# A change to a kernel

A Trainium2 kernel in raw Bass for eight cores. Each change is traced through the code before it is run; then its result is given, and at the end why.

## The inputs

The reference program's inputs, by name, type and shape, before any split over the cores:

~~~text
L0_attn_x: float32 [4, 4096, 1024]
L0_attn_ln1_w: float32 [1024]
L0_attn_ln1_b: float32 [1024]
L0_attn_qkv_w: float32 [3072, 1024]
L0_attn_qkv_b: float32 [3072]
L0_attn_proj_w: float32 [1024, 1024]
L0_attn_proj_b: float32 [1024]
L0_attn_ln2_w: float32 [1024]
L0_attn_ln2_b: float32 [1024]
L0_attn_fc1_w: float32 [4096, 1024]
L0_attn_fc1_b: float32 [4096]
L0_attn_fc2_w: float32 [1024, 4096]
L0_attn_fc2_b: float32 [1024]
L0_ffn_w1: float32 [8, 1024, 512]
L0_ffn_b1: float32 [8, 512]
L0_ffn_w2: float32 [8, 512, 1024]
L0_ffn_b2: float32 [8, 1024]
L0_ffn_centroids: float32 [8, 1024]
L0_ffn_w_route: float32 [8, 1024]
L0_c: float32 [4, 1024]
L0_wmod: float32 [1024, 6144]
~~~

## The kernel

This version passes the check below. Parts that the changes do not touch are left out, as marked.

~~~python
import numpy as np
import ml_dtypes
import concourse.bass as bass
import concourse.mybir as mybir
from concourse.bass_utils import run_bass_kernel_spmd
F32 = mybir.dt.float32
BF16 = mybir.dt.bfloat16
U32 = mybir.dt.uint32
AF = mybir.ActivationFunctionType
ALU = mybir.AluOpType
AX = mybir.AxisListType
ts = bass.ts
D = 1024
TOK = 128
NT_OWN = 16
NT_EXT = 18
HEADS = 16
WIN = 384
DFF = 4096
NEXP = 8
DEXP = 512
EPS = 1e-5
NT_A = 10
CAP_A = 384
CAP_B = 256
FAR = 1e6
NT_ALL = NT_OWN + CAP_A // 128
LW = 10
# ... lines 29 to 35 left out
        self.base = 0
    def bump(self, k=1):
        self.n += k
        return (self, k)
# ... lines 40 to 47 left out
    def op(self, eng, fn, inc=None):
        if inc is None:
            self.on(eng, fn)
        else:
            sem, k = inc
            self.on(eng, lambda e, f=fn, s=sem.h, kk=k: f(e).then_inc(s, kk))
# ... lines 54 to 60 left out
        self.base = 0
        self.top = nbytes
        self.off = 0
    def alloc(self, name, shape, dtype):
        esz = 2 if dtype == BF16 else 4
        elems = int(np.prod(shape[1:]))
        off = (self.off + 31) & ~31
        assert off + elems * esz <= self.top, (
            f"SBUF arena overflow: {name} {elems * esz}B at {off}")
        c0 = off // esz
        self.off = off + elems * esz
        return self.views[dtype][0:shape[0], c0:c0 + elems]
    def again(self, a, dtype):
        esz = 2 if a.dtype == BF16 else 4
        to = 2 if dtype == BF16 else 4
        c0 = a.offset % a.ap[0][0]
        n = a.ap[1][1]
        return self.views[dtype][0:a.ap[0][1], c0 * esz // to:(c0 + n) * esz // to]
def build_program():
    nc = bass.Bass("TRN2", target_bir_lowering=False, detect_race_conditions=False)
    def din(name, shape, dtype=F32):
        return nc.dram_tensor(name, list(shape), dtype, kind="ExternalInput").ap()
# ... lines 83 to 100 left out
    b1_fm_in = din("b1_fm_in", [128, 32])
# ... lines 102 to 110 left out
    def scr(name, shape, dtype=F32):
        return nc.dram_tensor(name, list(shape), dtype, kind="Internal").ap()
    s_h = scr("s_h", [NT_OWN, TOK, D])
    s_x1 = scr("s_x1", [NT_OWN, TOK, D])
    s_s2 = scr("s_s2", [NT_OWN, TOK, D])
    s_modrow = scr("s_modrow", [1, 4 * D])
    s_w = scr("s_w", [32, TOK, 4 * D], BF16)
    s_h2 = scr("s_h2", [NT_OWN * TOK, D], BF16)
    s_l = [scr("s_la", [NEXP * CAP_A, LW], U32),
           scr("s_lb", [NEXP * CAP_B, LW], U32)]
    y_out = nc.dram_tensor("y", [NT_ALL * TOK, D], F32, kind="ExternalOutput").ap()
# ... lines 122 to 125 left out
    ident_bf = sb("ident_bf", [128, 128], BF16)
    ident32 = sb("ident32", [128, 128], F32)
    b2_bf = sb("b2_bf", [NEXP, D], BF16)
# ... lines 129 to 136 left out
    def rs(i):
        return repl[:, i * D:(i + 1) * D]
    A = Arena(nc, nc.sbuf_base, nc.sbuf_top)
# ... lines 140 to 143 left out
    def bf(i):
        if i < 4:
            return pairs_ps[i // 2].ap()[:, (i % 2) * 512:(i % 2) * 512 + 512]
        return banks[i - 4].ap()
    def bb(i):
        if i < 4:
            return pairs_ps[i // 2].bitcast(BF16).ap()[
                :, (i % 2) * 1024:(i % 2) * 1024 + 1024]
        return banks[i - 4].bitcast(BF16).ap()
    E = Emitter()
    sem_stack = []
    def _alloc_sem(name):
        cm = nc.semaphore(name)
        h = cm.__enter__()
        sem_stack.append(cm)
        return Sem(h)
# ... lines 160 to 167 left out
    def barrier():
        for eng in ENGS:
            E.op(eng, lambda e: e.drain(), inc=BAR.bump())
        tgt = BAR.n
        for eng in ENGS:
            E.wait(eng, BAR, tgt)
# ... lines 174 to 176 left out
    def need(eng, *toks):
        for tk in toks:
            if tk is None or had.get((eng, id(tk[0])), 0) >= tk[1]:
                continue
            had[(eng, id(tk[0]))] = tk[1]
            E.wait(eng, tk[0], tk[1])
    def run(eng, fn, *toks):
        need(eng, *toks)
        E.op(eng, fn, inc=ES[eng].bump())
        return (ES[eng], ES[eng].n)
    def quiet(eng, fn, *toks):
        need(eng, *toks)
        E.on(eng, fn)
    def move(eng, dst, src, sem, *toks):
        need(eng, *toks)
        E.op(eng, lambda e: e.dma_start(dst, src), inc=sem.bump(16))
        return (sem, sem.n)
    def mms(out, pairs, *toks):
        n = len(pairs)
        for i, (l, r) in enumerate(pairs):
            fn = (lambda e, l=l, r=r, i=i: e.matmul(
                out, l, r, start=(i == 0), stop=(i == n - 1)))
            if i < n - 1:
                quiet("tensor", fn, *(toks if i == 0 else ()))
        return run("tensor", fn, *(toks if n == 1 else ()))
    def transposes(dst, src, n, *toks):
        for c in range(n):
            fn = (lambda e, c=c: e.transpose(
                dst[:, ts(c, 128)], src[:, ts(c, 128)], ident_bf[:, :]))
            if c < n - 1:
                quiet("tensor", fn, *(toks if c == 0 else ()))
        return run("tensor", fn, *(toks if n == 1 else ()))
# ... lines 209 to 217 left out
    def v3(a, n):
        return a.rearrange("p (c w) -> p c w", c=n)
# ... lines 220 to 222 left out
    A.off = A.base
# ... lines 224 to 229 left out
    A.off = off_k
    wmod_a = A.alloc("wmod_a", [128, 8 * 2048], BF16)
    A.off = off_k2
# ... lines 233 to 239 left out
    A.off = off_h
# ... lines 241 to 243 left out
    A.off = off_p
# ... lines 245 to 272 left out
    wm3 = v3(wmod_a, 8)
# ... lines 274 to 281 left out
    T_cast = {}
    def narrow(i, sem):
# ... lines 284 to 289 left out
        T_cast[i] = move("gpsimd", v3(s_w[i], 4 if i % 2 else 8), src, sem)
    dsem = {n: _alloc_sem(f"d_{n}") for n in (
# ... lines 292 to 295 left out
    T_c = move("sync", cfm[:, :], c_fm[:, :], dsem["c"])
    T_ln1 = move("scalar", lnfm[:, :], ln1_fm[:, :], dsem["ln1"])
    T_qkbin = move("scalar", qkb[:, :], qkvb_fm[:, :], dsem["qkb"])
    T_id = move("scalar", ident_bf[:, :], ident_bf_in[:, :], dsem["id"])
    T_xl, T_a, T_hst, T_hrdy, T_tr = {}, {}, {}, {}, {}
    def load_x(e):
        T_xl[e] = move("sync", xr[e % 3][:, :], x_ext[ts(e, 128), :],
                       dsem[f"x{e % 3}"], T_a.get(e - 3), T_hst.get(e - 3))
    for e_ in range(3):
        load_x(e_)
    move("sync", wr_st[:, :], wroute_fm[:, :], dsem["cen"])
    T_cen = move("sync", cent[:, :], cent_in[:, :], dsem["cen"])
    T_ln2 = move("sync", lnfm2[:, :], ln2_fm[:, :], dsem["ln2"])
    T_fb = move("sync", fc1b_fm[:, :], fc1b_fm_in[:, :], dsem["fb"])
    T_i32 = move("sync", ident32[:, :], ident32_in[:, :], dsem["i32"])
    T_wm = [move("gpsimd", wm3[:, 2 * i:2 * i + 2, :],
                 wmod_s[:, 2 * i:2 * i + 2, 0:2048], dsem[f"wm{i}"])
# ... lines 313 to 315 left out
    for nm in ("K", "V", "Q"):
        T_w[nm] = move("gpsimd", wq3[:, :, COL[nm]:COL[nm] + 1024],
                       wqkv_s[:, :, COL[nm]:COL[nm] + 1024], dsem["w" + nm])
    T_wp = move("gpsimd", wp3, wproj_s, dsem["wP"])
    T_pb = move("gpsimd", projb_bf[0:1, :], projb_row[0:1, :], dsem["pb"])
    T_mk = move("gpsimd", mask_bf[0:1, :], maskrow[0:1, :], dsem["mk"])
    T_b2 = move("gpsimd", b2_bf[:, :], b2_in[:, :], dsem["b2"])
    T_mq, T_mld, T_mrow = {}, {}, {}
    wq4 = v3(wmod_q, 8)
    def load_mod(i):
        T_mld[i] = move("gpsimd", wq4, wmod_s[:, :, 2048 + 256 * i:2304 + 256 * i],
                        dsem["wq"], T_mq.get(i - 1))
    load_mod(0)
    for i in range(4):
        narrow(i, dsem[f"c{i}"])
# ... lines 331 to 337 left out
    for k in range(8):
        for n in range(4):
            fn = (lambda e, k=k, n=n: e.matmul(
# ... lines 341 to 369 left out
    def ln_parts(e):
        x = xr[e % 3]
        sx, sh = stx[e % 2], sth[e % 2]
# ... lines 373 to 384 left out
        def p4():
            if 1 <= e <= 16:
                T_hst[e] = move("sync", s_h[e - 1, :, :], x[:, :],
                                dsem[f"sh{e % 3}"], T_hrdy[e])
# ... lines 389 to 411 left out
    def qk_unit(g, kind, m):
        t0 = 4 * g
        nt = min(4, NT_EXT - t0)
        lo, hi = 0, nt
        if kind == "Q":
            lo, hi = max(1, t0) - t0, min(17, t0 + nt) - t0
# ... lines 418 to 421 left out
        tk = mms(bf(FB[i])[:, 0:n],
                 [(wq3[:, k, c:c + 128], aT3[g % 2][:, k, lo * 128:hi * 128])
                  for k in range(8)], fdone[i], T_ws[kind],
                 *[T_aT[t0 + j] for j in range(lo, hi)])
        def evac():
            ring, dst = (8, qT3) if kind == "Q" else (12, kT3)
            p0 = ((t0 + lo) % ring) * 128
            fdone[i] = run("scalar", lambda en: en.activation(
                dst[:, m, p0:p0 + n], bf(FB[i])[:, 0:n], AF.Identity,
                bias=qkb[:, c // 128:c // 128 + 1],
# ... lines 432 to 438 left out
        tk = mms(bf(FB[i])[:, :],
                 [(aT3[g % 2][:, k, ts(e % 4, 128)],
                   wq3[:, k, 2048 + n * 512:2048 + n * 512 + 512])
                  for k in range(8)], fdone[i], T_ws["V"], T_aT[e])
# ... lines 443 to 457 left out
    def s_pair(p):
        e, pl = pr(p)
        toks = [T_ex.get(p - 2), T_Q[(e // 4, pl)]]
# ... lines 461 to 468 left out
        for hh in range(2):
            r = slice(hh * 64, hh * 64 + 64)
            b = bf((p % 2) * 2 + hh)
            for j, a, n in runs_:
                last = (hh == 1 and j + n == 3 and masked is None)
                fn = (lambda en, r=r, b=b, j=j, a=a, n=n: en.matmul(
# ... lines 475 to 482 left out
        if masked is not None:
            for hh in range(2):
                b = bf((p % 2) * 2 + hh)
                fn = (lambda en, b=b: en.matmul(
# ... lines 487 to 493 left out
    def softmax_pair(p):
# ... lines 495 to 499 left out
        for hh in range(2):
            T_ex[p] = run("scalar", lambda en, hh=hh: en.activation(
                Pb[p % 2][:, hh * WIN:(hh + 1) * WIN],
                bf((p % 2) * 2 + hh)[:, 0:WIN], AF.Exp,
                bias=nmax[p % 2][:, hh:hh + 1],
# ... lines 505 to 511 left out
    def pv_pair(p):
        e, pl = pr(p)
        toks = [T_cp[p]] + [T_V[(e - 1 + j, pl // 4)] for j in range(3)]
        if pl % 4 == 0:
            toks.append(T_oe.get((p - 4) // 4))
        for hh in range(2):
            hd = 2 * pl + hh
            for j in range(3):
                fn = (lambda en, hh=hh, hd=hd, j=j: en.matmul(
# ... lines 521 to 547 left out
    def proj_unit(e, n):
# ... lines 549 to 551 left out
        tk = mms(bf(FB[i])[:, :],
                 [(aoT[e % 2][:, ts(k, 128)], wp3[:, k, ts(n, 512)])
                  for k in range(8)]
                 + [(ones_bf[0:1, 0:128], c1_bf[0:1, ts(n, 512)])],
                 fdone[i], T_aoT[e], T_wp, T_c1s["c1"])
        if n == 1:
            T_pj[e] = tk
        def evac():
# ... lines 560 to 562 left out
            if n == 1:
                T_x1st[t] = move("sync", s_x1[t, :, :], h2[t % 2][:, :],
                                 dsem[f"s1{t % 2}"], T_x1[t])
        return evac
    def load_h(t):
        T_h2l[t] = move("sync", h2[t % 2][:, :], s_h[t, :, :],
                        dsem[f"h{t % 2}"], T_hst[t + 1], T_x1st.get(t - 2),
# ... lines 570 to 609 left out
        tk = mms(bf(FB[i])[0:1, :],
                 [(vb_bf[:, k:k + 1], wp3[:, k, ts(n, 512)]) for k in range(8)]
                 + [(ones_bf[0:1, 0:1], projb_bf[0:1, ts(n, 512)])],
                 T_c1s["vb"], T_wp, T_pb, T_ones, fdone[i])
# ... lines 614 to 620 left out
    tk = run("scalar", lambda e: e.activation(
        cssq[0:8, :], cent[0:8, :], AF.Square, accum_out=css[0:8, 0:1]), T_cen)
    tk = run("gpsimd", lambda e: e.tensor_scalar(
        css[0:8, 1:2], css[0:8, 0:1], 1e-24, None, ALU.max), tk)
    tk = run("gpsimd", lambda e: e.tensor_tensor(
        css[0:8, 0:1], css[0:8, 1:2], nhalf[0:8, :], ALU.pow), tk, T_nhalf)
    T_cn = run("vector", lambda e: e.tensor_scalar(
        cnorm_bf[0:8, :], cent[0:8, :], css[0:8, 0:1], None, ALU.mult), tk)
    def router_unit():
        i = fcnt[0] % 2
        fcnt[0] += 1
        for c in range(8):
            tk2 = run("tensor", lambda e, c=c: e.transpose(
# ... lines 634 to 640 left out
        tk = run("vector", lambda e: e.scalar_tensor_tensor(
            tmp, g, -1.0, g, ALU.mult, ALU.max), tok)
        tk = run("vector", lambda e: e.tensor_scalar(
            tmp, tmp, 0.25, None, ALU.max), tk)
        tk = run("vector", lambda e: e.tensor_scalar(
            g, g, 0.0, 2.0, ALU.is_ge, ALU.mult), tk)
        return run("vector", lambda e: e.scalar_tensor_tensor(
            g, g, -1.0, tmp, ALU.add, ALU.mult), tk)
    def mod_unit(i):
# ... lines 650 to 658 left out
        def evac():
            tk = fdone[fi] = run("scalar", lambda e: e.activation(
                g, bf(FB[fi])[0:1, 0:256], AF.Identity,
                bias=1.0 if j == 2 else 0.0), T_mq[i], T_mrow.get(i - 1))
            if j in (0, 3):
                tk = clamp(g, mrow[0:1, 256:512], tk)
            T_mrow[i] = move("sync", s_modrow[0:1, ts(i, 256)], g, dsem["mr"], tk)
# ... lines 666 to 669 left out
    for h in range(2):
        move("scalar", s_l[h][:, :], (spare_a, spare_b)[h][:, :], dsem["z"])
    def fill(k):
# ... lines 673 to 675 left out
        move("scalar", x, src, dsem["z"], T_z)
    off_a = A.off
    A.off = A.base
    wfc1_bf = A.alloc("wfc1_bf", [128, 8 * DFF], BF16)
    wfc2_bf = A.alloc("wfc2_bf", [128, 32 * D], BF16)
    x1r = [A.alloc(f"x1r{i}", [128, D], F32) for i in range(4)]
    zb = A.alloc("zb", [128, D], BF16)
    zT = [A.alloc(f"zT{i}", [128, 8 * 256], BF16) for i in range(2)]
    off_z = A.off
    lg_all = A.alloc("lg_all", [128, NT_OWN * 8], F32)
    mk_all = A.alloc("mk_all", [128, NT_OWN * 16], F32)
    vm_all = A.alloc("vm_all", [128, NT_OWN * 8], F32)
    idx_all = A.alloc("idx_all", [128, NT_OWN * 2], U32)
    macc = [A.alloc(f"macc{i}", [128, 8], BF16) for i in range(2)]
    base_c = A.alloc("base_c", [128, 16], F32)
    onesq = A.alloc("onesq", [128, 128], BF16)
    off_r = A.off
    xres = [A.alloc(f"xres{i}", [128, D], F32) for i in range(2)]
# ... lines 694 to 705 left out
    past = A.alloc("past", [128, 8], F32)
    prod = A.alloc("prod", [128, 16], F32)
    pick = A.alloc("pick", [128, 2], F32)
    garg = [A.alloc(f"garg{i}", [128, 16], F32) for i in range(2)]
# ... lines 710 to 715 stand in the diff
        + [f"x{i}" for i in range(4)] + [f"r{i}x" for i in range(2)]
        + [f"s{i}" for i in range(4)] + ["sh0", "sh1"]
        + [f"g{i}" for i in range(4)])}
    CAP = (CAP_A, CAP_B)
    bound = {}
    def set_bounds(e):
        for h in range(2):
            reg = e.alloc_register(f"bound{h}")
            e.reg_mov(reg, NEXP * CAP[h] - 1)
            bound[h] = e.snap(reg)
        reg = e.alloc_register("bound2")
        e.reg_mov(reg, NT_ALL * TOK - 1)
        bound[2] = e.snap(reg)
        reg = e.alloc_register("bound3")
        e.reg_mov(reg, NT_OWN * TOK - 1)
        bound[3] = e.snap(reg)
# ... lines 732 to 738 stand in the diff
        T_m1[t] = move("sync", x1r[t % 4][:, :], s_x1[t, :, :],
                       msem[f"x{t % 4}"], T_s2st.get(t - 4), T_u.get(t - 4),
                       *toks)
    def load_res(t):
        T_res[t] = move("sync", xres[t % 2][:, :], x_ext[ts(t + 1, 128), :],
# ... lines 744 to 750 stand in the diff
                     [(wf1[:, 8 * q + k, ts(m % 4, 128)], lnb2_bf[:, k:k + 1])
                      for k in range(8)], T_f1[q], T_lnb2, T_b1s.get(q - 1), tok)
        T_b1s[q] = run("vector", lambda e: e.tensor_tensor(
            fc1b_fm[:, 4 * q:4 * q + 4], bf(b)[:, 64 + 4 * q:68 + 4 * q],
# ... lines 755 to 759 left out
    def prep_parts(t, *toks):
        x, st, g = x1r[t % 4], stz[t % 4], t // 2
        tk = {}
        def p1():
            tk["s"] = ln_stats(x, st, T_m1[t])
            tk["r"] = ln_rstd(st, st[:, 14:15], tk["s"])
        def p2():
            T_zb[t] = run("vector", lambda en: en.tensor_scalar(
                zb[:, :], x[:, :], st[:, 12:13], st[:, 14:15],
# ... lines 769 to 777 stand in the diff
    def z_unit(t):
        i = fcnt[0] % 2
        fcnt[0] += 1
        T_zt[t] = transposes(bb(FB[i]), zb, 8, T_zb[t], fdone[i])
# ... lines 782 to 791 left out
    T_f1, T_f2 = {}, {}
    A.off = off_a
# ... lines 794 to 805 left out
    for p in range(0, NP + 6):
# ... lines 807 to 840 left out
        if p % 8 == 6 and p // 8 < 16:
            if p // 8 >= 4:
                narrow(p // 8, dsem[f"c{p // 8}"])
        if 113 <= p < 119:
            assert not queue and not lnq
            q = p - 113
            T_f1[q] = move("sync", wqkv_bf[:, ts(q, 4096)], s_w[2 * q],
                           dsem[f"f1{q}"], T_cast[2 * q], T_qkvdone)
# ... lines 849 to 857 left out
        if p == 128:
            for q in range(3):
                T_f2[q] = move("sync", kT[:, ts(q, 4096)], s_w[2 * q + 1],
                               msem[f"f2{q}"], T_cast[2 * q + 1], T_S[NP - 1])
# ... lines 862 to 879 left out
        if p < NP:
            t_pair(p)
        if 0 <= p - 1 < NP:
            pv_pair(p - 1)
# ... lines 884 to 889 stand in the diff
                           msem[f"f2{q}"], T_cast[2 * q + 1])
        if q == 3:
            T_row = [move("sync", rs(i), wide(j), msem[f"r{i}"])
                     for i, j in ((0, 2), (1, 1), (2, 0))]
            T_tri = move("sync", tri[:, :], tri_in[:, :], msem["tr"])
            T_ti = move("sync", ent[:, :], ent_in[:, :], msem["ti"])
            T_bc = move("sync", base_c[:, :], base_in[:, :], msem["bc"])
        if q in (3, 4):
            T_f1[q + 3] = move("sync", wfc1_bf[:, ts(q + 3, 4096)],
                               s_w[2 * q + 6], msem[f"f1{q + 3}"],
                               T_cast[2 * q + 6])
# ... lines 901 to 907 stand in the diff
        g, m = divmod(mu, 32)
        b = 2 + mu % 2
        T_mu1[mu] = mms(bf(b)[:, 0:256],
                        [(wf1[:, m // 4 * 8 + k, ts(m % 4, 128)], zT3[g % 2][:, k, :])
                         for k in range(8)], T_ge.get(mu - 2),
                        T_zTe[2 * g], T_zTe[2 * g + 1], T_w1s[m // 4])
        T_ge[mu] = run("scalar", lambda e: e.activation(
            tT[mu % 4][:, :], bf(b)[:, 0:256], AF.Gelu,
            bias=fc1b_fm[:, m:m + 1]), T_mu1[mu], T_2.get(mu - 4),
# ... lines 917 to 935 left out
    def take_out(g):
        for lt in range(2):
            t = 2 * g + lt
            for n in range(2):
                T_pa[(t, n)] = run("vector", lambda e, lt=lt, n=n, t=t:
                                   e.tensor_tensor(
                                       x1r[t % 4][:, ts(n, 512)],
                                       bf(4 + 2 * lt + n)[:, :],
                                       x1r[t % 4][:, ts(n, 512)], ALU.add),
                                   T_2o[t], T_zb[t])
    def out_parts(t):
# ... lines 947 to 957 stand in the diff
                             msem[f"s{t % 4}"], T_s2[t])
            if t + 2 < NT_OWN:
                load_res(t + 2)
        def p3():
            tk["s"] = ln_stats(y, st, T_s2[t])
            tk["r"] = ln_rstd(st, st[:, 14:15], tk["s"])
        def p4():
            T_u[t] = run("vector", lambda e: e.scalar_tensor_tensor(
                rs(3), y[:, :], st[:, 12:13], rs(0), ALU.subtract, ALU.mult),
                tk["s"], T_row[0])
        def p5():
            T_h2[t] = run("vector", lambda e: e.scalar_tensor_tensor(
                hb[:, :], rs(3), st[:, 14:15], rs(1), ALU.mult, ALU.add),
                T_u[t], tk["r"], T_row[1], T_h2st.get(t - 2),
                T_h2t.get(t - 2), T_sq.get(t - 2))
            T_h2st[t] = move("sync", s_h2[ts(t, 128), :], hb[:, :],
                             msem[f"sh{t % 2}"], T_h2[t])
            if t + 4 < NT_OWN:
                load_x1(t + 4)
        return [p1, p2, p3, p4, p5]
    def route_parts(t):
        hb, rn, h = h2b[t % 2], rin[t % 2], 0 if t < NT_A else 1
        lg = lg_all[:, ts(t, 8)]
        vm = vm_all[:, ts(t, 8)]
        mk = mk_all[:, ts(t, 16)]
        ga = garg[t % 2]
        tk = {}
        def p1():
# ... lines 986 to 994 stand in the diff
            tk["rn"] = run("gpsimd", lambda e: e.tensor_tensor(
                rn[:, 2:3], rn[:, 1:2], nhalf[:, :], ALU.pow), tk["x"], T_nhalf)
        def p3():
            T_lg[t] = mms(bf(1)[:, 0:16],
# ... lines 999 to 1032 left out
        def p6():
# ... lines 1034 to 1053 left out
                ALU.max), tk["s"])
            tk["g1"] = run("vector", lambda e: e.tensor_scalar(
                ent32[:, t * LW + 2:(t + 1) * LW], ga[:, 0:8], 0.5, 0.5, ALU.mult,
                ALU.add), tk["th"], T_ti)
            T_sc2[t] = []
            for j in range(2):
                need("gpsimd", T_idx[t], tk["g1"])
                sem = msem[f"g{2 * (t % 2) + j}"]
                E.op("gpsimd", lambda e, j=j: e.indirect_dma_start(
                    s_l[h][:, :], bass.IndirectOffsetOnAxis(
                        ap=idx_all[:, 2 * t + j:2 * t + j + 1], axis=0),
                    ent[:, ts(t, LW)], None, bounds_check=bound[h],
# ... lines 1066 to 1071 stand in the diff
            fold(mu // 4 + 1)
        if mu < 256:
            fc1(mu)
        if mu >= 2:
            fc2(mu - 2)
# ... lines 1077 to 1264 stand in the diff
    E.streams = {e: [] for e in ENGS}
    barrier()
    A.off = off_e
    hrow = [A.alloc(f"hrow{i}", [128, D], BF16) for i in range(2)]
# ... lines 1269 to 1273 left out
    gx = [A.alloc(f"gx{i}", [128, 8 * NT_OWN], F32) for i in range(2)]
    gs = A.alloc("gs", [128, 2 * NT_OWN], F32)
    gTb = A.alloc("gTb", [8, NT_OWN * TOK], BF16)
    assert A.off <= off_z
# ... lines 1278 to 1284 stand in the diff
        return bass.AP(a.tensor, a.offset, [[a.ap[0][0], 128], [a.ap[1][0], 16],
                                            [0, 8]])
    va = vm_all[:, :]
    v0 = bass.AP(va.tensor, va.offset, [[va.ap[0][0], 128], [8, 16]])
    v1 = bass.AP(va.tensor, va.offset + 1, [[va.ap[0][0], 128], [8, 16]])
    l3, x3, m3 = v3(lg_all, 16), v3(gx[0], 16), v3(gx[1], 16)
    tk = run("vector", lambda e: e.tensor_tensor(x3, l3, over(v0), ALU.subtract))
    tk = run("scalar", lambda e: e.activation(gx[0][:, :], gx[0][:, :], AF.Exp),
             tk)
    tk2 = run("vector", lambda e: e.tensor_tensor(m3, l3, over(v1), ALU.is_ge))
    tk = run("vector", lambda e: e.tensor_tensor(
        gx[0][:, :], gx[0][:, :], gx[1][:, :], ALU.mult), tk, tk2)
    tk = run("vector", lambda e: e.reduce_sum(gs[:, 0:16], x3, axis=AX.X), tk)
    tk = run("vector", lambda e: e.reciprocal(gs[:, 16:32], gs[:, 0:16]), tk)
# ... lines 1299 to 1302 left out
        tk = run("tensor", lambda e, t=t: e.transpose(
            bf(0)[0:8, 0:128], gx[0][:, ts(t, 8)], ident32[:, :]), T_gd, prev,
            T_i32)
# ... lines 1306 to 1310 left out
    for t in range(NT_OWN):
        tk = move("sync", hrow[t % 2][:, :], s_h2[ts(t, 128), :], fsem[f"h{t % 2}"],
                  f_tt.get(t - 2))
        T_sd = move("sync", sd[:, :], s_s2[t, :, :], fsem["s"], f_ost.get(t - 1))
# ... lines 1315 to 1317 left out
        for ex in range(NEXP):
# ... lines 1319 to 1338 left out
            f_e[(t, ex)] = tk
        for nn in range(2):
            f_o[t] = run("tensor", lambda e, nn=nn, t=t: e.matmul(
                bf(4 + nn)[:, :], gTb[0:8, ts(t, 128)], b2_bf[0:8, ts(nn, 512)],
# ... lines 1343 to 1349 stand in the diff
        f_ost[t] = move("sync", y_out[ts(t, 128), :], yd[:, :], fsem["o"], tk)
    need("sync", f_ost[NT_OWN - 1])
    general = E.streams
    E.streams = usual
# ... lines 1354 to 1360 stand in the diff
            with e.If_ne(reg, 0):
                for f in general[eng]:
                    f(e)
        E.on(eng, fn)
    for eng in ENGS:
        last_part(eng)
    return finalize()
def _stage_inputs(inputs):
    f32 = np.float32
    def spare(n, cap):
        out = np.zeros((n, LW), np.uint32)
        out[:, 0] = np.arange(n) % (NT_OWN * TOK)
        out[:, 1] = NT_OWN * TOK + np.arange(n) % cap
        return out
    ent = np.zeros((128, 16, LW), np.uint32)
    ent[:, :, 0:2] = (np.arange(128)[:, None] + 128 * np.arange(16))[:, :, None]
    x = np.asarray(inputs["L0_attn_x"], f32)
    c = np.asarray(inputs["L0_c"], f32)
    shared = {
# ... lines 1380 to 1455 left out
~~~

## The check

Each version is built for the chip and then run in the instruction-level simulator with its race detector on. The run must end, and the outputs must be finite and agree with the reference within bounds. A version can fail by a data race, a semaphore race, a deadlock, NaN or inf, wrong values, a read of memory that it has not written, or a refusal by the build. The simulator fills memory that was never written with NaN and refuses most reads of bytes that still belong to an earlier tile.

## Change 1, to the kernel above

~~~diff
--- before.py
+++ after.py
@@ -710,6 +710,29 @@
     wf1 = v3(wfc1_bf, 64)
     wf2 = v3(wfc2_bf, 32)
     zT3 = [v3(z, 8) for z in zT]
+    lst = [A.alloc("lst0", [128, 8 * 3 * LW], U32),
+           A.alloc("lst1", [128, 8 * 2 * LW], U32)]
+    lst32 = [A.again(l, F32) for l in lst]
+    sel_bf = A.alloc("sel_bf", [8, 8 * 128], BF16)
+    b1fm = A.alloc("b1fm", [128, 32], F32)
+    nsel = A.alloc("nsel", [128, 32], F32)
+    cnt = A.alloc("cnt", [128, 16], F32)
+    bad = A.alloc("bad", [128, 4], F32)
+    bad_bf = A.alloc("bad_bf", [128, 1], BF16)
+    flag = A.alloc("flag", [1, 1], U32)
+    hT = A.alloc("hT", [128, 4 * CAP_A], BF16)
+    A.off = A.base + 2 * 65536
+    off_e = A.off
+    xs = [A.again(x1r[0], BF16)[:, 0:D], A.again(x1r[0], BF16)[:, D:2 * D],
+          A.again(x1r[1], BF16)[:, 0:D], A.again(x1r[1], BF16)[:, D:2 * D],
+          zT[1][:, 0:D], zT[1][:, D:2 * D]]
+    A.off += 4 * 4096
+    xT = A.alloc("xT", [128, 8 * CAP_A], BF16)
+    yo = [xres[0], xres[1], x1r[2], x1r[3], rs(3)]
+    w13 = v3(wfc1_bf, 64)
+    w23 = v3(wfc2_bf, 32)
+    xT3 = v3(xT, 8)
+    hT3 = v3(hT, 4)
     msem = {n: _alloc_sem(f"m_{n}") for n in (
         [f"f1{i}" for i in range(8)] + [f"f2{i}" for i in range(8)]
         + [f"c{i}" for i in range(16, 32)] + ["f2b", "tr", "bc", "ti", "r0", "r1", "r2"]
@@ -732,7 +755,7 @@
     E.on("gpsimd", set_bounds)
     def wide(j):
         return bass.AP(s_modrow.tensor, j * D, [[0, 128], [1, D]])
-    T_m1, T_res, T_s2, T_s2st, T_u, T_h2 = {}, {}, {}, {}, {}, {}
+    T_s2m, T_m1, T_res, T_s2, T_s2st, T_u, T_h2 = {}, {}, {}, {}, {}, {}, {}
     T_h2st, T_sc2, T_h2t, T_h2e, T_sq, T_lg = {}, {}, {}, {}, {}, {}
     T_lgd, T_pos, T_posd, T_msk, T_idx, T_macc = {}, {}, {}, {}, {}, {}
     def load_x1(t, *toks):
@@ -744,7 +767,7 @@
                         msem[f"r{t % 2}x"], T_s2.get(t - 2))
     T_zt, T_zTe, T_zb, T_mu1, T_ge, T_2, T_2o, T_pa = {}, {}, {}, {}, {}, {}, {}, {}
     T_w1s, T_b1s = {}, {}
-    bk0 = [None]
+    last = {0: None, 1: None}
     def fold(q, b=1, tok=None):
         for m in range(4 * q, 4 * q + 4):
             tk = mms(bf(b)[:, 64 + m:65 + m],
@@ -769,9 +792,9 @@
                 ALU.subtract, ALU.mult), tk["r"], tk["s"], T_zt.get(t - 1),
                 *toks)
         def p3():
-            T_zt[t] = transposes(bb(0), zb, 8, T_zb[t], bk0[0])
+            T_zt[t] = transposes(bb(0), zb, 8, T_zb[t], last[0])
         def p4():
-            bk0[0] = T_zTe[t] = run("vector", lambda en: en.tensor_copy(
+            last[0] = T_zTe[t] = run("vector", lambda en: en.tensor_copy(
                 zT3[g % 2][:, :, ts(t % 2, 128)], v3(bb(0), 8)),
                 T_zt[t], T_mu1.get((g - 1) * 32 - 1))
         return [p1, p2, p3, p4]
@@ -884,6 +907,10 @@
     for n in ("s10", "s11", "sh0", "sh1", "sh2", "mr", "z"):
         need("sync", (dsem[n], dsem[n].n))
     barrier()
+    esem = {n: _alloc_sem(f"e_{n}") for n in (
+        [f"w1{i}" for i in range(8)] + [f"w2{i}" for i in range(8)]
+        + ["b1", "gb", "la", "lb"] + [f"xs{i}" for i in range(6)]
+        + [f"yo{i}" for i in range(5)])}
     for q in range(8):
         if q not in T_f2:
             T_f2[q] = move("sync", wfc2_bf[:, ts(q, 4096)], s_w[2 * q + 1],
@@ -901,7 +928,13 @@
     for t in (0, 1):
         load_res(t)
     T_f2b = move("gpsimd", fc2b_bf[0:1, :], fc2b_row[0:1, :], msem["f2b"])
+    T_b1 = move("gpsimd", b1fm[:, :], b1_fm_in[:, :], esem["b1"])
     T_onesq = run("vector", lambda e: e.memset(onesq[:, :], 1.0))
+    for e_ in range(NEXP):
+        c = ident_bf[0:8, e_:e_ + 1]
+        T_sel = run("vector", lambda e, e_=e_, c=c: e.tensor_copy(
+            sel_bf[0:8, ts(e_, 128)],
+            bass.AP(c.tensor, c.offset, [[c.ap[0][0], 8], [0, 128]])), T_id)
     for i in range(2):
         T_macc[i] = run("vector", lambda e, i=i: e.memset(macc[i][:, :], 0.0))
     def fc1(mu):
@@ -947,11 +980,11 @@
         y, st, hb = x1r[t % 4], sty_[t % 2], h2b[t % 2]
         tk = {}
         def p1():
-            tk["a"] = run("vector", lambda e: e.tensor_tensor(
+            T_s2m[t] = run("vector", lambda e: e.tensor_tensor(
                 y[:, :], y[:, :], rs(2), ALU.mult), T_pa[(t, 1)], T_row[2])
         def p2():
             T_s2[t] = run("vector", lambda e: e.tensor_tensor(
-                y[:, :], y[:, :], xres[t % 2][:, :], ALU.add), tk["a"],
+                y[:, :], y[:, :], xres[t % 2][:, :], ALU.add), T_s2m[t],
                 T_res[t])
             move("sync", s_s2[t, :, :], y[:, :], msem[f"s{t % 4}"], T_s2[t])
             T_s2st[t] = move("sync", y_out[ts(t, 128), :], y[:, :],
@@ -986,9 +1019,9 @@
             T_sq[t] = run("scalar", lambda e: e.activation(
                 sqj[:, :], hb[:, :], AF.Square, accum_out=rn[:, 0:1]), T_h2[t],
                 T_sq.get(t - 1))
-            T_h2t[t] = transposes(bb(0), hb, 8, T_h2[t], bk0[0])
+            T_h2t[t] = transposes(bb(0), hb, 8, T_h2[t], last[0])
         def p2():
-            bk0[0] = T_h2e[t] = run("vector", lambda e: e.tensor_copy(
+            last[0] = T_h2e[t] = run("vector", lambda e: e.tensor_copy(
                 h2T[:, :], bb(0)[:, :]), T_h2t[t], T_lg.get(t - 1))
             tk["x"] = run("gpsimd", lambda e: e.tensor_scalar(
                 rn[:, 1:2], rn[:, 0:1], 1e-24, None, ALU.max), T_sq[t])
@@ -1066,6 +1099,147 @@
                     oob_is_err=False), inc=sem.bump(16))
                 T_sc2[t].append((sem, sem.n))
         return [p1, p2, p3, p4, p5, p6]
+    NTL, W = (3, 2), 128
+    ITEMS = [(h, e) for h in range(2) for e in range(NEXP)]
+    NI = len(ITEMS)
+    TILES = [(i, j) for i, (h, e) in enumerate(ITEMS) for j in range(NTL[h])]
+    nxt = {i: [n for n, x in enumerate(TILES) if x[0] == i] for i in range(NI)}
+    first = {i: nxt[i][0] for i in range(NI)}
+    T_e1, T_e2, T_l = {}, {}, {}
+    T_xsl, T_xt, T_xe, X_f1, T_g, X_f2, T_fv, T_add = (
+        {}, {}, {}, {}, {}, {}, {}, {})
+    GB = rs(2)
+    T_gb = []
+    two = [False]
+    def load_expert(i):
+        T_e1[i] = move("sync", wfc1_bf[:, ts(i, 4096)], s_w[16 + 2 * i],
+                       esem[f"w1{i}"], T_cast[16 + 2 * i], T_mu1[227 + 4 * i])
+        T_e2[i] = move("sync", wfc2_bf[:, ts(i, 4096)], s_w[17 + 2 * i],
+                       esem[f"w2{i}"], T_cast[17 + 2 * i], T_2[227 + 4 * i],
+                       T_2o.get(NT_OWN - 1) if i == 7 else None)
+    def load_list(h):
+        lo, hi = (0, NT_A) if h == 0 else (NT_A, NT_OWN)
+        sc = [tk for t in range(max(lo, hi - 2), hi) for tk in T_sc2[t]]
+        T_l[h] = move("sync", v3(lst[h], 8),
+                      s_l[h].rearrange("(e p j) c -> p e (j c)", e=8, j=NTL[h]),
+                      esem[("la", "lb")[h]], *sc)
+    def entry(n):
+        i, j = TILES[n]
+        h, ex = ITEMS[i]
+        return h, ex, (ex * NTL[h] + j) * LW, W
+    def load_xs(n):
+        h, ex, c, w = entry(n)
+        hi = (NT_A, NT_OWN)[h]
+        need("gpsimd", T_l[h], T_xt.get(n - 6), T_h2st[hi - 2], T_h2st[hi - 1])
+        if n < 4:
+            need("gpsimd", T_u[12 + n // 2], T_s2st[12 + n // 2])
+        elif n < 6:
+            need("gpsimd", T_mu1[255])
+        sem = esem[f"xs{n % 6}"]
+        E.op("gpsimd", lambda e: e.indirect_dma_start(
+            xs[n % 6][0:w, :], None, s_h2[:, :], bass.IndirectOffsetOnAxis(
+                ap=lst[h][0:w, c:c + 1], axis=0),
+            bounds_check=bound[3], oob_is_err=True), inc=sem.bump(16))
+        T_xsl[n] = (sem, sem.n)
+    def turn(n):
+        i, j = TILES[n]
+        h, ex, c, w = entry(n)
+        def one(k):
+            bk = n % 2 if two[0] else 0
+            b = bb(bk)
+            fn = (lambda e: e.transpose(
+                b[:, k * w:(k + 1) * w], xs[n % 6][0:w, ts(k, 128)],
+                ident_bf[0:w, 0:w]))
+            if k < 7:
+                quiet("tensor", fn, T_xsl[n], last[bk], T_id)
+                return
+            T_xt[n] = run("tensor", fn)
+            last[bk] = T_xe[n] = run("scalar", lambda e: e.activation(
+                xT3[:, :, ts(j, w)], v3(b[:, 0:8 * w], 8), AF.Copy), T_xt[n],
+                X_f1.get((i - 1, 3)), T_mu1[223], T_zt[NT_OWN - 1])
+            if 6 <= n + 6 < len(TILES):
+                load_xs(n + 6)
+        fs = [lambda k=k: one(k) for k in range(8)]
+        return fs if two[0] else fs + [lambda: None] * 3
+    def first_mm(i, m):
+        h, ex = ITEMS[i]
+        w, nt = CAP[h], NTL[h]
+        u = 4 * i + m
+        X_f1[(i, m)] = mms(bf(2 + u % 2)[:, 0:w],
+                           [(w13[:, ex * 8 + k, ts(m, 128)], xT3[:, k, 0:w])
+                            for k in range(8)],
+                           T_g.get(u - 2), T_e1[ex],
+                           T_ge[254 + u] if u < 2 else None,
+                           *[T_xe[first[i] + j] for j in range(nt)])
+        T_g[u] = run("scalar", lambda e: e.activation(
+            hT3[:, m, 0:w], bf(2 + u % 2)[:, 0:w], AF.Gelu,
+            bias=b1fm[:, 4 * ex + m:4 * ex + m + 1]), X_f1[(i, m)], T_b1,
+            X_f2.get(first[i] - 1))
+    def second_mm(n, deal):
+        i, j = TILES[n]
+        h, ex, c, w = entry(n)
+        b = 4 + 2 * (n % 2)
+        cg = c + 2 + ex
+        free = ((T_s2[14],), (T_s2[15],), (T_u.get(14), T_s2st[14]),
+                (T_u.get(15), T_s2st[15]), (T_h2.get(15),))[n] if n < 5 else (
+                    T_add[n - 5],)
+        for nn in range(2):
+            ml = [(hT3[:, m, ts(j, w)], w23[:, ex * 4 + m, ts(nn, 512)])
+                  for m in range(4)]
+            ml.append((sel_bf[0:8, ex * 128:ex * 128 + w],
+                       b2_bf[0:8, ts(nn, 512)]))
+            for m, (l, r) in enumerate(ml):
+                fn = (lambda e, nn=nn, l=l, r=r, m=m: e.matmul(
+                    bf(b + nn)[0:w, :], l, r, start=(m == 0), stop=(m == 4)))
+                toks = (T_fv.get(n - 2), T_g[4 * i + 3], T_e2[ex], T_sel, T_b2,
+                        T_pa[(14 + n, nn)] if n < 2 else None)
+                if m < 4:
+                    quiet("tensor", fn, *toks)
+                else:
+                    X_f2[n] = run("tensor", fn)
+                deal()
+            T_fv[n] = run("vector", lambda e, nn=nn: e.scalar_tensor_tensor(
+                yo[n % 5][0:w, ts(nn, 512)], bf(b + nn)[0:w, :],
+                lst32[h][0:w, cg:cg + 1], GB[0:w, ts(nn, 512)], ALU.mult,
+                ALU.mult), X_f2[n], T_l[h], T_gb[0], *free)
+        before = [T_add[k] for k in nxt.get(i - 1, ())]
+        hi = (NT_A, NT_OWN)[h]
+        need("gpsimd", T_fv[n], *before, *[T_s2st[t] for t in range(hi - 4, hi)])
+        sem = esem[f"yo{n % 5}"]
+        E.op("gpsimd", lambda e: e.indirect_dma_start(
+            y_out[:, :], bass.IndirectOffsetOnAxis(
+                ap=lst[h][0:w, c + 1:c + 2], axis=0),
+            yo[n % 5][0:w, :], None, bounds_check=bound[2], oob_is_err=True,
+            compute_op=ALU.add), inc=sem.bump(16))
+        T_add[n] = (sem, sem.n)
+    T_flag = []
+    def flagged():
+        tk = run("vector", lambda e: e.reduce_sum(nsel[:, :], v3(mk_all, 32),
+                                                  axis=AX.X))
+        T_n = run("vector", lambda e: e.tensor_reduce(
+            bad[:, 0:1], nsel[:, :], AX.X, ALU.max), tk)
+        for h in range(2):
+            tk = run("tensor", lambda e, h=h: e.matmul(
+                bf(1)[:, ts(h, 8)], onesq[:, :], macc[h][:, :], start=True,
+                stop=True))
+        for h in range(2):
+            tk2 = run("vector", lambda e, h=h: e.tensor_scalar(
+                cnt[:, ts(h, 8)], bf(1)[:, ts(h, 8)], float(CAP[h]) - 1.0, None,
+                ALU.subtract), tk)
+        T_cnt = tk2
+        tk = run("vector", lambda e: e.tensor_reduce(
+            bad[:, 1:2], cnt[:, :], AX.X, ALU.max), tk2)
+        tk = run("vector", lambda e: e.tensor_reduce(
+            bad[:, 2:3], bad[:, 0:2], AX.X, ALU.max), tk, T_n)
+        tk = run("vector", lambda e: e.tensor_scalar(
+            bad_bf[:, :], bad[:, 2:3], 1.5, None, ALU.is_ge), tk)
+        tk = run("tensor", lambda e: e.matmul(
+            bf(1)[0:1, 16:17], bad_bf[:, :], onesq[:, 0:1], start=True, stop=True),
+            tk)
+        last[1] = run("vector", lambda e: e.tensor_copy(flag[0:1, :],
+                                                       bf(1)[0:1, 16:17]), tk)
+        T_flag.append(last[1])
+        two[0] = True
     chores = [f for t in (2, 3) for f in prep_parts(t)]
     for mu in range(256 + 2):
         if mu % 4 == 1 and mu // 4 < 7 and mu // 4 + 1 not in T_w1s:
@@ -1077,188 +1251,64 @@
             g, m = divmod(mu - 2, 32)
             if m == 31:
                 take_out(g)
-                for t in (2 * g, 2 * g + 1):
-                    chores += out_parts(t)
-                if g + 2 < 8:
-                    for t in (2 * g + 4, 2 * g + 5):
-                        chores += prep_parts(t)
-                for t in (2 * g, 2 * g + 1):
-                    chores += route_parts(t)
+                if g < 7:
+                    for t in (2 * g, 2 * g + 1):
+                        chores += out_parts(t)
+                    if g + 2 < 8:
+                        for t in (2 * g + 4, 2 * g + 5):
+                            chores += prep_parts(t)
+                    for t in (2 * g, 2 * g + 1):
+                        chores += route_parts(t)
+                if g == 6:
+                    chores[10:10] = [lambda: [load_xs(n) for n in range(3)]]
+                    chores += [lambda n=n: [f() for f in turn(n)]
+                               for n in range(3)]
         if mu % 12 == 6 and mu // 12 < 16:
             narrow(16 + mu // 12, msem[f"c{16 + mu // 12}"])
+        if mu == 222:
+            load_list(0)
+        if mu >= 232 and mu % 4 == 0:
+            load_expert((mu - 232) // 4)
         if chores and mu % 32 >= 2:
             chores.pop(0)()
-    esem = {n: _alloc_sem(f"e_{n}") for n in (
-        [f"w1{i}" for i in range(8)] + [f"w2{i}" for i in range(8)]
-        + ["b1", "gb", "la", "lb"] + [f"xs{i}" for i in range(8)]
-        + [f"yo{i}" for i in range(5)])}
-    T_e1, T_e2 = {}, {}
-    def load_expert(i):
-        T_e1[i] = move("sync", wfc1_bf[:, ts(i, 4096)], s_w[16 + 2 * i],
-                       esem[f"w1{i}"], T_cast[16 + 2 * i], T_mu1[255])
-        T_e2[i] = move("sync", wfc2_bf[:, ts(i, 4096)], s_w[17 + 2 * i],
-                       esem[f"w2{i}"], T_cast[17 + 2 * i], T_2o[NT_OWN - 1])
-    load_expert(0)
-    load_expert(1)
-    for i, f in enumerate(chores):
-        if i == 10:
-            for e_ in range(2, NEXP):
-                load_expert(e_)
-        f()
-    for n in ["sh0", "sh1"] + [f"s{i}" for i in range(4)]:
-        need("gpsimd", (msem[n], msem[n].n))
-    for n in [f"g{i}" for i in range(4)]:
-        need("gpsimd", (msem[n], msem[n].n))
-    barrier()
-    A.off = A.base
-    w1_bf = A.alloc("w1_bf", [128, NEXP * 8 * DEXP], BF16)
-    w2_bf = A.alloc("w2_bf", [128, NEXP * 4 * D], BF16)
-    off_e = A.off
-    xs = [A.alloc(f"xs{i}", [128, D], BF16) for i in range(8)]
-    xT = A.alloc("xT", [128, 8 * 512], BF16)
-    assert A.off <= off_z
-    A.off = off_r
-    hT = A.alloc("hT", [128, 4 * 512], BF16)
-    yo = [A.alloc(f"yo{i}", [128, D], F32) for i in range(5)]
-    off_f = A.off
-    sel_bf = A.alloc("sel_bf", [8, 8 * 128], BF16)
-    b1fm = A.alloc("b1fm", [128, 32], F32)
-    lst = [A.alloc("lst0", [128, 8 * 3 * LW], U32),
-           A.alloc("lst1", [128, 8 * 2 * LW], U32)]
-    lst32 = [A.again(l, F32) for l in lst]
-    nsel = A.alloc("nsel", [128, 32], F32)
-    cnt = A.alloc("cnt", [128, 16], F32)
-    bad = A.alloc("bad", [128, 4], F32)
-    bad_bf = A.alloc("bad_bf", [128, 1], BF16)
-    flag = A.alloc("flag", [1, 1], U32)
-    w13 = v3(w1_bf, 64)
-    w23 = v3(w2_bf, 32)
-    xT3 = v3(xT, 8)
-    hT3 = v3(hT, 4)
-    NTL, W = (3, 2), 128
-    ITEMS = [(h, e) for h in range(2) for e in range(NEXP)]
-    TILES = [(i, j) for i, (h, e) in enumerate(ITEMS) for j in range(NTL[h])]
-    first = {}
-    for n, (i, j) in enumerate(TILES):
-        first.setdefault(i, n)
-    T_xsl, T_xt, T_xe, T_f1, T_g, T_f2, T_fv, T_add = (
-        {}, {}, {}, {}, {}, {}, {}, {})
-    T_l = [move("scalar", v3(lst[h], 8),
-                s_l[h].rearrange("(e p j) c -> p e (j c)", e=8, j=NTL[h]),
-                esem[("la", "lb")[h]]) for h in range(2)]
-    def entry(n):
-        i, j = TILES[n]
-        h, ex = ITEMS[i]
-        return h, ex, (ex * NTL[h] + j) * LW, W
-    def load_xs(n):
-        h, ex, c, w = entry(n)
-        need("gpsimd", T_l[h], T_xt.get(n - 8))
-        sem = esem[f"xs{n % 8}"]
-        E.op("gpsimd", lambda e: e.indirect_dma_start(
-            xs[n % 8][0:w, :], None, s_h2[:, :], bass.IndirectOffsetOnAxis(
-                ap=lst[h][0:w, c:c + 1], axis=0),
-            bounds_check=bound[3], oob_is_err=True), inc=sem.bump(16))
-        T_xsl[n] = (sem, sem.n)
-    for n in range(3):
+    assert not chores
+    load_expert(7)
+    o, r = [out_parts(t) for t in (14, 15)], [route_parts(t) for t in (14, 15)]
+    for k in range(2):
+        o[0][k]()
+        o[1][k]()
+        if k == 0:
+            T_gb.append(move("scalar", GB, wide(3), esem["gb"], T_s2m[15]))
+    for n in range(3, 6):
         load_xs(n)
-    T_b1 = move("gpsimd", b1fm[:, :], b1_fm_in[:, :], esem["b1"])
-    T_gb = move("gpsimd", rs(0), wide(3), esem["gb"])
-    for n in range(3, 8):
-        load_xs(n)
-    for e_ in range(NEXP):
-        c = ident_bf[0:8, e_:e_ + 1]
-        T_sel = run("vector", lambda e, e_=e_, c=c: e.tensor_copy(
-            sel_bf[0:8, ts(e_, 128)],
-            bass.AP(c.tensor, c.offset, [[c.ap[0][0], 8], [0, 128]])))
-    tk = run("vector", lambda e: e.reduce_sum(nsel[:, :], v3(mk_all, 32),
-                                              axis=AX.X))
-    T_n = run("vector", lambda e: e.tensor_reduce(
-        bad[:, 0:1], nsel[:, :], AX.X, ALU.max), tk)
-    for h in range(2):
-        tk = run("tensor", lambda e, h=h: e.matmul(
-            bf(3)[:, ts(h, 8)], onesq[:, :], macc[h][:, :], start=True,
-            stop=True))
-    for h in range(2):
-        tk2 = run("vector", lambda e, h=h: e.tensor_scalar(
-            cnt[:, ts(h, 8)], bf(3)[:, ts(h, 8)], float(CAP[h]) - 1.0, None,
-            ALU.subtract), tk)
-    T_cnt = tk2
-    tk = run("vector", lambda e: e.tensor_reduce(
-        bad[:, 1:2], cnt[:, :], AX.X, ALU.max), tk2)
-    tk = run("vector", lambda e: e.tensor_reduce(
-        bad[:, 2:3], bad[:, 0:2], AX.X, ALU.max), tk, T_n)
-    tk = run("vector", lambda e: e.tensor_scalar(
-        bad_bf[:, :], bad[:, 2:3], 1.5, None, ALU.is_ge), tk)
-    tk = run("tensor", lambda e: e.matmul(
-        bf(3)[0:1, 16:17], bad_bf[:, :], onesq[:, 0:1], start=True, stop=True),
-        tk)
-    T_flag = run("vector", lambda e: e.tensor_copy(flag[0:1, :],
-                                                   bf(3)[0:1, 16:17]), tk)
-    def turn(n):
-        i, j = TILES[n]
-        h, ex, c, w = entry(n)
-        b = bb(n % 2)
-        for k in range(8):
-            fn = (lambda e, k=k: e.transpose(
-                b[:, k * w:(k + 1) * w], xs[n % 8][0:w, ts(k, 128)],
-                ident_bf[0:w, 0:w]))
-            if k < 7:
-                quiet("tensor", fn, T_xsl[n], T_xe.get(n - 2), T_id)
-        T_xt[n] = run("tensor", fn)
-        T_xe[n] = run("scalar", lambda e: e.activation(
-            xT3[:, :, ts(j, w)], v3(b[:, 0:8 * w], 8), AF.Copy), T_xt[n],
-            T_f1.get((i - 1, 3)))
-        if n + 8 < len(TILES):
-            load_xs(n + 8)
-    def first_mm(i, m):
-        h, ex = ITEMS[i]
-        w, nt = CAP[h], NTL[h]
-        u = 4 * i + m
-        T_f1[(i, m)] = mms(bf(2 + u % 2)[:, 0:w],
-                           [(w13[:, ex * 8 + k, ts(m, 128)], xT3[:, k, 0:w])
-                            for k in range(8)],
-                           T_g.get(u - 2), T_e1[ex], T_flag,
-                           *[T_xe[first[i] + j] for j in range(nt)])
-        T_g[u] = run("scalar", lambda e: e.activation(
-            hT3[:, m, 0:w], bf(2 + u % 2)[:, 0:w], AF.Gelu,
-            bias=b1fm[:, 4 * ex + m:4 * ex + m + 1]), T_f1[(i, m)], T_b1,
-            T_f2.get(first[i] - 1))
-    def second_mm(n):
-        i, j = TILES[n]
-        h, ex, c, w = entry(n)
-        b = 4 + 2 * (n % 2)
-        cg = c + 2 + ex
-        for nn in range(2):
-            T_f2[n] = mms(bf(b + nn)[0:w, :],
-                          [(hT3[:, m, ts(j, w)],
-                            w23[:, ex * 4 + m, ts(nn, 512)]) for m in range(4)]
-                          + [(sel_bf[0:8, ex * 128:ex * 128 + w],
-                              b2_bf[0:8, ts(nn, 512)])],
-                          T_fv.get(n - 2), T_g[4 * i + 3], T_e2[ex], T_sel)
-            T_fv[n] = run("vector", lambda e, nn=nn: e.scalar_tensor_tensor(
-                yo[n % 5][0:w, ts(nn, 512)], bf(b + nn)[0:w, :],
-                lst32[h][0:w, cg:cg + 1], rs(0)[0:w, ts(nn, 512)], ALU.mult,
-                ALU.mult), T_f2[n], T_add.get(n - 5), T_l[h], T_gb)
-        before = [T_add[k] for k in nxt.get(i - 1, ())]
-        need("gpsimd", T_fv[n], *before)
-        sem = esem[f"yo{n % 5}"]
-        E.op("gpsimd", lambda e: e.indirect_dma_start(
-            y_out[:, :], bass.IndirectOffsetOnAxis(
-                ap=lst[h][0:w, c + 1:c + 2], axis=0),
-            yo[n % 5][0:w, :], None, bounds_check=bound[2], oob_is_err=True,
-            compute_op=ALU.add), inc=sem.bump(16))
-        T_add[n] = (sem, sem.n)
-    NI = len(ITEMS)
-    nxt = {i: [n for n, x in enumerate(TILES) if x[0] == i] for i in range(NI)}
-    for n in nxt[0]:
-        turn(n)
+    o[0][2]()
+    o[1][2]()
+    late = [o[0][3], o[0][4], o[1][3], o[1][4], r[0][0], r[0][1], r[1][0], r[0][2],
+            r[1][1], r[0][3], r[0][4], r[0][5], r[1][2], r[1][3], r[1][4], r[1][5]]
+    def some(k=1):
+        for f in late[:k]:
+            f()
+        del late[:k]
     for i in range(NI):
+        if i == 4:
+            assert not late
+            load_list(1)
+            flagged()
         for m in range(4):
             first_mm(i, m)
-        for n in nxt.get(i + 1, ()):
-            turn(n)
+            if i:
+                some()
+        fs = [f for n in nxt.get(i + 1, ()) for f in turn(n)]
+        total, given = 10 * len(nxt[i]), [0, 0]
+        def deal():
+            given[0] += 1
+            to = min(len(fs), -(-len(fs) * given[0] // (total - 5)))
+            while given[1] < to:
+                fs[given[1]]()
+                given[1] += 1
         for n in nxt[i]:
-            second_mm(n)
+            second_mm(n, deal)
+            some(1 if i else 2)
     for i in range(5):
         need("gpsimd", (esem[f"yo{i}"], esem[f"yo{i}"].n))
     usual, known = E.streams, dict(had)
@@ -1278,7 +1328,6 @@
     A.off = off_r
     yd = A.alloc("yd", [128, D], F32)
     sd = A.alloc("sd", [128, D], F32)
-    assert A.off <= off_f
     fsem = {n: _alloc_sem(f"f_{n}") for n in ("b1", "h0", "h1", "s", "o")}
     T_fb1 = move("gpsimd", b1r[0:1, :], b1_row[0:1, :], fsem["b1"])
     def over(a):
@@ -1343,7 +1392,7 @@
                 start=False, stop=True))
         for nn in range(2):
             tok_y = run("vector", lambda e, nn=nn: e.tensor_tensor(
-                yd[:, ts(nn, 512)], bf(4 + nn)[:, :], rs(0)[:, ts(nn, 512)],
+                yd[:, ts(nn, 512)], bf(4 + nn)[:, :], GB[:, ts(nn, 512)],
                 ALU.mult), f_o[t], f_ost.get(t - 1))
         tk = run("vector", lambda e: e.tensor_tensor(
             yd[:, :], yd[:, :], sd[:, :], ALU.add), tok_y, T_sd)
@@ -1354,7 +1403,7 @@
     had.clear()
     had.update(known)
     def last_part(eng):
-        need(eng, T_flag)
+        need(eng, T_flag[0])
         def fn(e):
             reg = e.alloc_register(f"flag_{eng}")
             e.reg_load(reg, flag[0:1, 0:1])
~~~

### Trace

1. The hunks in order.
 - Allocations: `lst`, `sel_bf`, `b1fm`, `nsel`, `cnt`, `bad`, `flag`, `hT` go after `garg`. `xs` becomes six views of `x1r[0]`, `x1r[1]`, `zT[1]`. `xT` sits at `A.base + 131072 + 16384`. `yo` becomes `xres[0..1]`, `x1r[2..3]`, `rs(3)`.
 - `bk0` becomes `last[0]`, `last[1]`; `esem` moves earlier, with six `xs` semaphores.
 - `T_b1` and `sel_bf` are filled before the MLP loop; `tk["a"]` becomes `T_s2m`.
 - Expert functions move before the loop. `load_expert`, `load_list(0)` and the first gathers go inside it.
 - The tail of `out_parts`/`route_parts` for tiles 14 and 15 is interleaved with the experts (`late`). The barrier between the phases is gone.
 - The general path uses `GB = rs(2)`; `T_flag` becomes a list.

2. Layout. `wfc1_bf` and `wfc2_bf` take 65536 bytes each, so `x1r` starts at `A.base + 131072`. Four tiles of 4096 bytes end at +16384. `xT` is 8*384*2 = 6144 bytes, at +16384..22528. `zb` is 2048 at +16384..18432, `zT[0]` 4096 at 18432..22528, `zT[1]` 22528..26624. So `xT` covers exactly `zb` and `zT[0]`, and `xs[4]`, `xs[5]` are `zT[1]`. The views are consistent. Afterwards `A.off` is set to `off_a` and later to `off_e`; the line `A.off = off_a` is printed before lines 794 to 805, so the next allocations do not depend on the moved offset. Arena growth: 960+640+2048+128+128+64+16+2+4+3072, about 7 KB; the old tail allocation held `hT` 4096 and five `yo` of 4096 from `off_r`, so room of 24 KB and more past `off_r` existed. Whether the new end fits turns on left-out lines 694 to 705; no total can be formed.

3. Are the new tiles in memory still used by the attention phase when `T_b1`, `T_sel` write them? Both come after `barrier()`, and the earlier DMAs on `s10`, `s11`, `sh0` to `sh2`, `mr` and `z` are awaited by the `need("sync", ...)` lines. `narrow` moves are DRAM to DRAM. `ident_bf` lies outside the arena. Closed by that barrier.

4. Gathers 0 to 2. `load_xs(0)` needs `T_l[0]`, `T_h2st[8]`, `T_h2st[9]`, `T_u[12]`, `T_s2st[12]`. They are inserted by `chores[10:10]` at g = 6, m = 31, i.e. mu - 2 = 223, mu = 225. Are chores empty then? In each group of 32 steps 30 are popped (mu%32 >= 2). A group adds 10 out, 8 prep and 12 route: 30. At mu = 225, mu%32 = 1, so no pop. Initial chores are 8, gone before mu = 33. So at 225 the queue is empty, 10 out parts of 12 and 13 come first, then the gathers, then 12 route parts (prep absent, g+2 = 8), then three `turn` chores: 10+1+12+3 = 26 pops from mu = 226 to 251. `assert not chores` holds. `T_l[0]` is set at mu = 222. Routes of tiles 8 and 9 belong to g = 4, long done, so `T_sc2[8]`, `[9]` exist.

5. `load_list(0)` waits only on tiles 8 and 9's scatters: do earlier ones count? Semaphores are `g{2*(t%2)+j}`, so tile 8's count covers 0,2,4,6,8 on `g0`,`g1`, and tile 9's the odd ones. A total equal to all increments means all landed. For list h=1, `load_list(1)` waits tiles 14 and 15 in the same way. Tile 10's scatters already bump `g0` and `g1` before `load_list(0)` is called, but the waited value is tile 8's. Could tile 10's increments fill the count while tile 8 has not landed? The scatter of tile t from `ent[:, ts(t, LW)]` has its own slot, so no reuse wait is visible. Issue order on one gpsimd queue is not completion order, and the Trainium skill says two in-flight DMAs that share a semaphore can satisfy a wait early. `load_list(0)` is at mu = 222, and by then scatters of tiles 10 and 11 (g = 5, added at mu = 193, 30 chores: 10+8+12, finished by mu = 223) are being emitted. Tile 10's route ends about chore 24, popped near mu = 217. So wait value 16*5 on `g0` is asked while the count's sixth increment may be in flight: `need("gpsimd", T_idx[t], tk["g1"])` names no earlier scatter.

6. Is that ordering supplied elsewhere? Scatter waiter lines 1053 to 1066 show only `need("gpsimd", T_idx[t], tk["g1"])`. Before the change the tail waited the full totals: `need("gpsimd", (msem[n], msem[n].n))` for `g0..g3`, then `barrier()`, so the value could only be met by all increments. The removed lines take that protection away. For h = 0 the new wait is for an intermediate total, 5*16 = 80, while tile 10 raises `g0` towards 96. Gpsimd needs waited on other things order program flow, not completion of tile 8's scatter. By real time tile 8 (g = 4) finished about 32 steps earlier, but no wait orders it against tile 10's increment. A wait that different increments can meet is a semaphore race if the detector judges statically by ordering.

7. Does the passing code hold the same pattern? `T_s2st` is on `msem[f"s{t%4}"]`, two DMAs per tile; the next tile t+4's store reads `x1r` loaded after `T_s2st.get(t - 4)`, which orders it. `sh{t%2}`: `T_h2st.get(t - 2)` orders. `c`, `w1`: one each. `mr` chains through `T_mrow.get(i - 1)`. The old code chained reused semaphores, while `g` ones were waited at the total only. `z` and `cen` are also waited at totals. This agrees with the suspicion: the intermediate wait on `g` is new.

8. `T_h2st[8]`, `[9]` for gathers: chained on `sh0`, `sh1`, fine. For all-tile coverage the chain implies earlier ones. `y_out` adds wait `T_s2st[6..9]`, chained per `s{t%4}`.

9. Experts' weights: `load_expert(i)` writes `wfc1_bf` slice i after `T_mu1[227+4i]`; the last group's blocks m = 4i..4i+3 run at mu = 224+4i..227+4i, so slice i is free. At i = 0, mu = 232, `T_2[227]` was set at mu = 229. For i = 6, mu = 256, `T_2[251]` exists. `load_expert(7)` comes after the loop. Fine.

10. `xT` overwrite: `turn(0)` waits `T_mu1[223]` (last read of `zT[0]`, g = 6) and `T_zt[15]` for `zb`. Gathers 4 and 5 wait `T_mu1[255]`. `yo[0]` waits `T_s2[14]`, `yo[4] = rs(3)` waits `T_h2.get(15)`; `second_mm(4)` lies in item 1, after `late[0..3]` ran through `some(2)` in item 0, so the token exists. `GB` load waits `T_s2m[15]`; same-queue vector order covers 14.

11. `late`: item 0 takes 6, items 1 and 2 take 4+3 each, so 16 are used by item 2, and `assert not late` at i = 4 holds. Route evacuation through bank 0 shares `last[0]`. `flagged` uses bank 1 after `T_lgd` readers, whose lines are left out.

12. Ranking: the certain structural loss is the full-total wait on `g0..g3`, replaced for list 0 by a wait that later scatters can meet. The space sum and the bank 1 reuse rest on left-out lines. The forecast is a semaphore race at `load_list(0)`.

Verdict before the run: it fails with a semaphore race (chance of passing: 30 in 100).

### Result

The version failed with a semaphore race.

~~~text
SemaphoreRace: Pool (I-19364) increments semaphore 210:m_g0 from 80 to 96 and is not ordered after SP (I-376)'s wait for it >= 80, which can be met by Pool (I-19193) (incremented it to 16), Pool (I-19227) (incremented it to 32), Pool (I-19262) (incremented it to 48), Pool (I-19297) (incremented it to 64), Pool (I-19331) (incremented it to 80) and also by Pool (I-19227) (incremented it to 32), Pool (I-19262) (incremented it to 48), Pool (I-19297) (incremented it to 64), Pool (I-19331) (incremented it to 80) and this update: on hardware the wait may pass after either.
~~~

## Trying a fix

Steps 5 and 6 found it: SP's wait for m_g0 >= 80 is load_list(0)'s for tile 8, and Pool's 80-to-96 increment is tile 10's scatter. Each scatter must wait for tile t - 2's pair; tile 9's wait on g2 and g3 needs the same.

~~~diff
--- before.py
+++ after.py
@@ -1091,5 +1091,5 @@
             T_sc2[t] = []
             for j in range(2):
-                need("gpsimd", T_idx[t], tk["g1"])
+                need("gpsimd", T_idx[t], tk["g1"], *T_sc2.get(t - 2, ()))
                 sem = msem[f"g{2 * (t % 2) + j}"]
                 E.op("gpsimd", lambda e, j=j: e.indirect_dma_start(
@@ -1131,5 +1131,6 @@
         h, ex, c, w = entry(n)
         hi = (NT_A, NT_OWN)[h]
-        need("gpsimd", T_l[h], T_xt.get(n - 6), T_h2st[hi - 2], T_h2st[hi - 1])
+        need("gpsimd", T_l[h], T_xt.get(n - 6), T_h2st[hi - 2], T_h2st[hi - 1],
+             T_h2st.get(14), T_h2st.get(15))
         if n < 4:
             need("gpsimd", T_u[12 + n // 2], T_s2st[12 + n // 2])
~~~

Each scatter now follows the increments that earlier waits count. A hidden fault is closed too: spare entries of list 0 name rows n % 2048, so expert 4's unfilled slots (gathers 12 to 14) can read tile 14's rows, whose store was not awaited. Both stores are emitted before those gathers, so no wait cycle arises and no memory is added. The SBUF total and bank 1 reuse in left-out lines remain the risk. Chance of passing: 77 in 100.

The patched version failed with a data race.

~~~text
RaceCondition: Single-core race (core 0)
WRITE(repl) without proper synchronization with prior op READ(repl) which is DVE instruction #1151, but this WRITE is only synchronized with DVE instructions through #1150.
Prior Instruction I-15754 : DVE TensorScalarPtr out=[dt.bfloat16@arena_43_set+85248:[[95024, 128], [1, 1024]]] in=[dt.float32@repl_set+3072:[[4096, 128], [1, 1024]], dt.float32@arena_43_set+45422:[[47512, 128], [1, 1]], dt.float32@repl_set+1024:[[4096, 128], [1, 1024]]] op0=AluOpType.mult reverse0=False op1=AluOpType.add reverse1=False apply_transpose=False is_tensor_scalar_addr=False is_scalar_tensor_tensor=True is_tensor_tensor_scan=False negate_second_output=False  update:S[ev_vector]++1
[cut]
~~~

### A second try, on top of the first

The m_g0 race is gone; another fault shows. DVE #1151 reads repl_set+3072 and +1024 and writes a bf16 tile: it is T_h2[14], reading rs(3) and rs(1). The writer is cut; likely it is T_u[15], which overwrites rs(3). In late, T_u[14] and T_h2[14] run back to back (#1150, #1151), then T_fv[1]'s two halves, then T_u[15]. T_h2[14]'s wait on T_u[14] gives the 1150. T_u[15] waits only on tk["s"] and T_row[0]. Before the change, p3 of tile 15 followed p5 of tile 14, so tk["s"] covered that read; calling o[0][2] and o[1][2] before late took this away. T_u must wait for T_h2 of tile t - 1, the last reader of rs(3). T_fv[4], the other writer of rs(3), already waits for T_h2[15].

~~~diff
--- before.py
+++ after.py
@@ -998,5 +998,5 @@
             T_u[t] = run("vector", lambda e: e.scalar_tensor_tensor(
                 rs(3), y[:, :], st[:, 12:13], rs(0), ALU.subtract, ALU.mult),
-                tk["s"], T_row[0])
+                tk["s"], T_row[0], T_h2.get(t - 1))
         def p5():
             T_h2[t] = run("vector", lambda e: e.scalar_tensor_tensor(
~~~

T_h2[14] is emitted before T_u[15] on the same queue, so the new wait orders the rewrite of rs(3) and cannot close a cycle; earlier tiles are already in that order. The list-order waits stay. What remains is another reuse of scratch by the interleaved route parts of tiles 14 and 15, whose vector lines are partly left out, and the expert phase, which this run may not have reached. Chance of passing: 71 in 100.

The patched version passed the check.

The run confirms that both reported races are gone; the patched version was not run on a chip. The patch cures them and gives up the overlap of a scatter with tile t - 2's pair. The waits on `T_h2st.get(14), T_h2st.get(15)` were never tested alone. By the emission order, gather 10 already takes the wait for tile 14's store and gather 11 takes both, so these two gathers of expert 3, whose entries name rows of tiles 0 to 11 only, wait without need. "T_fv[4], the other writer of rs(3)" is false: `yo[n % 5]` makes tiles 9, 14 and on write it, behind `T_add[n - 5]`.

## Why change 1 failed

The first rule comes from the message and the DMA page of the Trainium skill: a wait on an intermediate count is sound only if later increments come after the wait or after the increments it counts. Two DMAs in flight on one semaphore can fill each other's count. Before the change the totals and `barrier()` protected the lists.

The second fault has its own rule, taken from the second message: an overwrite must be ordered after the last read of the old bytes, and the check does not take Vector queue order for that. Statistics of tile t, made after tile t - 1's `T_h2`, had carried this order. Hoisting both p3 calls left `rs(3)`, which is shared by all tiles, with no such token.

A chip is exposed to the first fault too: that page says such a wait can pass before the data has landed, so the list may be read with an old entry.

The trace in hindsight. The forecast was right: steps 5 and 6 decided it.

Step 8 closes "for gathers: chained on `sh0`, `sh1`, fine" too soon. Likely, shown by no run: `np.arange(n) % (NT_OWN * TOK)` runs up to 2047, while half A's tiles fill only 1280 rows, so a spare entry can name a row whose store is not awaited. The patched version waits for the last two stores.

Step 10 checks `T_h2.get(15)` before `yo[4]` but not `T_u[15]`, which `late` places after `T_h2[14]` with no token for that read; the second run reported that read. The writer's record is cut, and the pass with the one added wait on `T_u` bears out that it is `T_u[15]`.

Space in step 2 and bank 1 in step 11 rested on left-out lines; the patched version alters neither and passed.

To carry over. When a full-total semaphore wait before a barrier is replaced by an earlier wait for part of the stream, check whether later DMAs on that semaphore are issued only after the wait, or only after the DMAs that it counts complete; if neither holds, chain them or give each awaited part its own semaphore. When parts of two tiles are interleaved, check each shared buffer for a wait that only the old order supplied.
